# Load schedule of the closing stage (tables CLOSING and CLOSING_ALONE) in the fused two-layer graph attention kernel

A Trainium2 kernel in Tile, reviewed for correctness before it was run.

## The reference

~~~python
import numpy as np
import jax
import jax.numpy as jnp
def _softmax(x, axis=-1):
    return jax.nn.softmax(x, axis=axis)
def _gelu(x):
    return jax.nn.gelu(x, approximate=True)
def _silu(x):
    return jax.nn.silu(x)
def _sigmoid(x):
    return jax.nn.sigmoid(x)
def _layernorm(x, axis=-1, eps=1e-5):
    m = jnp.mean(x, axis=axis, keepdims=True)
    v = jnp.var(x, axis=axis, keepdims=True)
    return (x - m) / jnp.sqrt(v + eps)
def _scatter_add(tgt, idx, src, axis=0):
    return tgt.at[idx].add(src)
def _segment_sum(src, seg, n):
    return jax.ops.segment_sum(src, seg, n)
kernel_name = 'mk_adj_resnorm_d2_adj_256_610800'
def setup_inputs(seed: int = 0):
    np.random.seed(seed)
    _w = jnp.asarray
    def _rec_inputs():
        import jax
        import jax.numpy as jnp
        _gk = jax.random.key(seed)
        x = -0.0005207 + 1.001 * jax.random.normal(jax.random.fold_in(_gk, 1), (8, 2048, 256), jnp.float32)
        _a = jax.random.bernoulli(jax.random.fold_in(_gk, 2), 0.0078125, (2048, 2048))
        _a = jnp.logical_or(_a, jnp.swapaxes(_a, -1, -2))
        _a = jnp.logical_or(_a, jnp.eye(2048, dtype=bool))
        adj = _a.astype(jnp.int32)
        return x, adj
    x, adj = _rec_inputs()
    def _L0_gnn_setup():
        import jax, jax.numpy as jnp
        import numpy as np
        import math
        CHUNK = 256
        NUM_HEADS = 4
        EPS = 1e-05
        key = jax.random.key(seed)
        ks = jax.random.split(key, 12)
        B, N, F = (4, 2048, 256)
        x = jax.random.normal(ks[0], (B, N, F), dtype=jnp.float32)
        adj_matrix = jax.random.randint(ks[1], (N, N), 0, 2, dtype=jnp.int32)
        s = 1.0 / math.sqrt(F)
        Wq = jax.random.normal(ks[2], (F, F), dtype=jnp.float32) * s
        bq = jnp.zeros((F,), dtype=jnp.float32)
        Wk = jax.random.normal(ks[3], (F, F), dtype=jnp.float32) * s
        bk = jnp.zeros((F,), dtype=jnp.float32)
        Wv = jax.random.normal(ks[4], (F, F), dtype=jnp.float32) * s
        bv = jnp.zeros((F,), dtype=jnp.float32)
        Wo = jax.random.normal(ks[5], (F, F), dtype=jnp.float32) * s
        bo = jnp.zeros((F,), dtype=jnp.float32)
        gamma = jnp.ones((F,), dtype=jnp.float32)
        beta = jnp.zeros((F,), dtype=jnp.float32)
        return {'x': x, 'adj_matrix': adj_matrix, 'Wq': Wq, 'bq': bq, 'Wk': Wk, 'bk': bk, 'Wv': Wv, 'bv': bv, 'Wo': Wo, 'bo': bo, 'gamma': gamma, 'beta': beta}
    _L0_gnn_all = _L0_gnn_setup()
    _L0_gnn_in = {k: v for k, v in _L0_gnn_all.items() if k in ('Wq', 'bq', 'Wk', 'bk', 'Wv', 'bv', 'Wo', 'bo', 'gamma', 'beta', )}
    del _L0_gnn_all
    def _L1_gnn_setup():
        import jax, jax.numpy as jnp
        import numpy as np
        B, N, IN_F = (8, 1024, 256)
        N_H, D_F = (4, 64)
        NEG_SLOPE = 0.2
        key = jax.random.key(seed)
        k1, k2, k3, k4 = jax.random.split(key, 4)
        h = jax.random.normal(k1, (B, N, IN_F), dtype=jnp.float32)
        adj = jax.random.randint(k2, (N, N), 0, 2, dtype=jnp.int32)
        W = jax.random.normal(k3, (IN_F, N_H * D_F), dtype=jnp.float32) * IN_F ** (-0.5)
        a = jax.random.normal(k4, (N_H, 2 * D_F), dtype=jnp.float32) * D_F ** (-0.5)
        return {'h': h, 'adj': adj, 'W': W, 'a': a}
    _L1_gnn_all = _L1_gnn_setup()
    _L1_gnn_in = {k: v for k, v in _L1_gnn_all.items() if k in ('W', 'a', )}
    del _L1_gnn_all
    return {
        "x": x,
        "adj": adj,
        "L0_gnn_Wq": _L0_gnn_in["Wq"],
        "L0_gnn_bq": _L0_gnn_in["bq"],
        "L0_gnn_Wk": _L0_gnn_in["Wk"],
        "L0_gnn_bk": _L0_gnn_in["bk"],
        "L0_gnn_Wv": _L0_gnn_in["Wv"],
        "L0_gnn_bv": _L0_gnn_in["bv"],
        "L0_gnn_Wo": _L0_gnn_in["Wo"],
        "L0_gnn_bo": _L0_gnn_in["bo"],
        "L0_gnn_gamma": _L0_gnn_in["gamma"],
        "L0_gnn_beta": _L0_gnn_in["beta"],
        "L1_gnn_W": _L1_gnn_in["W"],
        "L1_gnn_a": _L1_gnn_in["a"],
    }
def reference(x, adj, L0_gnn_Wq, L0_gnn_bq, L0_gnn_Wk, L0_gnn_bk, L0_gnn_Wv, L0_gnn_bv, L0_gnn_Wo, L0_gnn_bo, L0_gnn_gamma, L0_gnn_beta, L1_gnn_W, L1_gnn_a):
    import jax
    import jax.numpy as jnp
    def _L0_gnn_ref(x, adj_matrix, Wq, bq, Wk, bk, Wv, bv, Wo, bo, gamma, beta):
        import jax, jax.numpy as jnp
        import numpy as np
        import math
        CHUNK = 256
        NUM_HEADS = 4
        EPS = 1e-05
        B, N, Fin = x.shape
        H = NUM_HEADS
        Dout = Wq.shape[0]
        Dh = Dout // H
        Nc = N // CHUNK
        q = (x @ Wq.T + bq).reshape(B, N, H, Dh).transpose(0, 2, 1, 3)
        k = (x @ Wk.T + bk).reshape(B, N, H, Dh).transpose(0, 2, 1, 3)
        v = (x @ Wv.T + bv).reshape(B, N, H, Dh).transpose(0, 2, 1, 3)
        kc = k.reshape(B, H, Nc, CHUNK, Dh)
        vc = v.reshape(B, H, Nc, CHUNK, Dh)
        scores = jnp.einsum('bhnd,bhjcd->bhnjc', q, kc) / jnp.sqrt(jnp.asarray(Dh, dtype=q.dtype))
        scores = jnp.clip(scores, -10.0, 10.0)
        mask = adj_matrix.reshape(N, Nc, CHUNK)[None, None]
        scores = jnp.where(mask == 0, jnp.asarray(-10.0, scores.dtype), scores)
        attn = jax.nn.softmax(scores, axis=-1)
        ctx = jnp.einsum('bhnjc,bhjcd->bhnd', attn, vc)
        ctx = ctx.transpose(0, 2, 1, 3).reshape(B, N, Dout)
        out = ctx @ Wo.T + bo
        out = out + x
        mu = jnp.mean(out, axis=-1, keepdims=True)
        var = jnp.mean(jnp.square(out - mu), axis=-1, keepdims=True)
        out = (out - mu) * jax.lax.rsqrt(var + EPS) * gamma + beta
        return out
    def _L1_gnn_ref(h, adj, W, a):
        import jax, jax.numpy as jnp
        import numpy as np
        B, N, IN_F = (8, 1024, 256)
        N_H, D_F = (4, 64)
        NEG_SLOPE = 0.2
        Wh = (h @ W).reshape(h.shape[0], h.shape[1], N_H, D_F)
        a_src, a_dst = (a[:, :D_F], a[:, D_F:])
        s_src = jnp.einsum('bnhd,hd->bnh', Wh, a_src)
        s_dst = jnp.einsum('bnhd,hd->bnh', Wh, a_dst)
        e = s_src[:, :, None, :] + s_dst[:, None, :, :]
        e = jnp.where(e > 0, e, NEG_SLOPE * e)
        mask = (adj != 0)[None, :, :, None]
        e = jnp.where(mask, e, -jnp.inf)
        alpha = jax.nn.softmax(e, axis=2)
        alpha = jnp.nan_to_num(alpha, nan=0.0)
        h_out = jnp.einsum('bijh,bjhd->bihd', alpha, Wh)
        h_out = h_out.reshape(h.shape[0], h.shape[1], N_H * D_F)
        return jax.nn.elu(h_out)
    x = _layernorm(x + _L0_gnn_ref(x, adj, L0_gnn_Wq, L0_gnn_bq, L0_gnn_Wk, L0_gnn_bk, L0_gnn_Wv, L0_gnn_bv, L0_gnn_Wo, L0_gnn_bo, L0_gnn_gamma, L0_gnn_beta), axis=-1)
    x = _layernorm(x + _L1_gnn_ref(x, adj, L1_gnn_W, L1_gnn_a), axis=-1)
    return x
~~~

## The kernel before

This version deadlocked:

~~~text
DeadlockException: Deadlock detected!
Tile x1g_12729 (needed by I-12730, InstDMACopy from kernel.py::671) is waiting for a slot of tag 'xb' of pool 'blocks' (bufs=2); all of that tag's slots are held by x1g_12298, x1g_12517.
Tile ps_12981 (needed by I-12982, InstMatmult from kernel.py::312) is waiting for a slot of tag 'psA0' of pool 'psA' (bufs=1); all of that tag's slots are held by ps_12972.
If the tiles on a line above must be live at the same time, raise bufs= for their tag or give some of them another tag.
  line 944, in kernel: with tile.TileContext(nc) as tc:
~~~

~~~python
from contextlib import ExitStack
import concourse.bass as bass
import concourse.tile as tile
from concourse import mybir
from concourse.masks import make_identity
from concourse._compat import with_exitstack
F32 = mybir.dt.float32
BF16 = mybir.dt.bfloat16
I32 = mybir.dt.int32
I8 = mybir.dt.int8
U8 = mybir.dt.uint8
AF = mybir.ActivationFunctionType
ALU = mybir.AluOpType
AX = mybir.AxisListType
P = 128
CH = 512
@with_exitstack
def adj_resnorm_kernel(
    ctx: ExitStack,
    tc: tile.TileContext,
    x: bass.AP,
    adj: bass.AP,
    wqT: bass.AP,
    bq: bass.AP,
    wkT: bass.AP,
    bk: bass.AP,
    wvT: bass.AP,
    bv: bass.AP,
    woT: bass.AP,
    bo: bass.AP,
    gamma: bass.AP,
    beta: bass.AP,
    w1: bass.AP,
    a_src: bass.AP,
    a_dst: bass.AP,
    out: bass.AP,
):
    nc = tc.nc
    B, N, F = x.shape
    H, D = a_src.shape
    NT = N // P
    NCH = N // CH
    KC = F // P
    HP = H // 2
    D1 = D + 1
    EPS = 1e-5
    SLOPE = 0.2
    CHUNK = 256
    NK = N // CHUNK
    KT = CHUNK // P
    QT = CH // P
    CLIP = 10.0 * 8.0
    FAR = 100.0
    BANKS = (6, 5, 5)
    assert D == 64 and KC == HP and 2 * D == P and sum(BANKS) == NT
    SQ = 32
    QS = HP * NK
    SLOTS = NCH * QS
    UNITS = [(m, h) for m in range(len(BANKS)) for h in range(H)]
    FIRST = [sum(BANKS[:m]) for m in range(len(BANKS))]
    TILES = len(UNITS) * NT
    STEP = TILES // SLOTS
    LATE = 16
    WIDE = max(BANKS)
    JG = 2
    PART = 2
    assert TILES == STEP * SLOTS == 3 * PART * SLOTS // 2 and NT % JG == 0
    assert LATE * STEP % NT == 0 and LATE % 2 == 0
    consts = ctx.enter_context(tc.tile_pool(name="consts", bufs=1))
    big = ctx.enter_context(tc.tile_pool(name="big", bufs=1))
    prp = ctx.enter_context(tc.tile_pool(name="prp", bufs=6))
    ep = ctx.enter_context(tc.tile_pool(name="ep", bufs=4))
    slabs = ctx.enter_context(tc.tile_pool(name="slabs", bufs=4))
    edges = ctx.enter_context(tc.tile_pool(name="edges", bufs=4))
    blocks = ctx.enter_context(tc.tile_pool(name="blocks", bufs=2))
    small = ctx.enter_context(tc.tile_pool(name="small", bufs=2))
    psA = ctx.enter_context(tc.tile_pool(name="psA", bufs=1, space=bass.MemoryType.PSUM))
    psC = ctx.enter_context(tc.tile_pool(name="psC", bufs=1, space=bass.MemoryType.PSUM))
    psL = ctx.enter_context(tc.tile_pool(name="psL", bufs=1, space=bass.MemoryType.PSUM))
    ctx.enter_context(
        tc.manual_schedule(
            engines={
                mybir.EngineType.PE,
                mybir.EngineType.Activation,
                mybir.EngineType.DVE,
                mybir.EngineType.Pool,
                mybir.EngineType.SP,
            }
        )
    )
    turn_of = [0]
    def two_banks(shape, name, dtype=F32):
        turn_of[0] = (turn_of[0] + 1) % 3
        return psA.tile(shape, dtype, tag=f"psA{turn_of[0]}", name=name)
    qT = big.tile([P, KC, N], F32, tag="qT", name="qT")
    kT = big.tile([P, KC, N], F32, tag="kT", name="kT")
    h1 = big.tile([P, NT, F], F32, tag="h1", name="h1")
    vaug = big.tile([P, NT, H, D1], F32, tag="vaug", name="vaug")
    clipD = [tc.dram_tile([P, NT, CH], I8, name=f"clipD{q}") for q in range(NCH)]
    edgeD = [tc.dram_tile([P, NT, n * P], U8, name=f"edgeD{m}") for m, n in enumerate(BANKS)]
    rowD = tc.dram_tile([B, H, N], F32, name="rowD")
    x1D = tc.dram_tile([B, N, F], F32, name="x1D")
    ctxD = tc.dram_tile([B, N, F], F32, name="ctxD")
    identb = consts.tile([P, P], BF16, tag="identb", name="identb")
    make_identity(nc, identb)
    identf = consts.tile([P, P], F32, tag="identf", name="identf")
    make_identity(nc, identf)
    def weights(ap, name):
        t = consts.tile([P, KC, F], F32, tag=name, name=name)
        nc.scalar.dma_start(out=t, in_=ap.rearrange("(c p) f -> p c f", p=P))
        return t
    def column(ap, name):
        t = consts.tile([P, KC], F32, tag=name, name=name)
        nc.scalar.dma_start(out=t, in_=ap.rearrange("(c p) -> p c", p=P))
        return t
    def row(ap, name):
        t = consts.tile([P, F], F32, tag=name, name=name)
        nc.scalar.dma_start(out=t, in_=ap.partition_broadcast(P))
        return t
    wk_sb = weights(wkT, "wk_sb")
    bk_sb = column(bk, "bk_sb")
    wv_sb = weights(wvT, "wv_sb")
    wq_sb = weights(wqT, "wq_sb")
    bq_sb = column(bq, "bq_sb")
    wo_sb = weights(woT, "wo_sb")
    bv_sb = column(bv, "bv_sb")
    bo_sb = row(bo, "bo_sb")
    gamma_sb = row(gamma, "gamma_sb")
    beta_sb = row(beta, "beta_sb")
    w1_sb = consts.tile([P, KC, F + 2 * H], F32, tag="w1_sb", name="w1_sb")
    nc.scalar.dma_start(out=w1_sb[:, :, :F], in_=w1.rearrange("(c p) f -> p c f", p=P))
    nhalf = consts.tile([P, QT], F32, tag="nhalf", name="nhalf")
    nc.gpsimd.memset(nhalf, -0.5)
    nc.gpsimd.memset(vaug[:, :, :, D:D1], 1.0)
    aa = []
    for a in (a_src, a_dst):
        a_sb = small.tile([P, F], F32, tag="acc", name="a_sb")
        nc.scalar.dma_start(out=a_sb, in_=a.rearrange("h d -> (h d)").partition_broadcast(P))
        aa.append(a_sb)
    def finish_constants():
        for k, a_sb in enumerate(aa):
            for c in range(KC):
                wa = small.tile([P, F], F32, tag="ee", name="wa")
                nc.vector.tensor_mul(wa, w1_sb[:, c, :F], a_sb)
                nc.vector.tensor_reduce(
                    w1_sb[:, c, F + k * H : F + (k + 1) * H],
                    wa.rearrange("p (h d) -> p h d", h=H),
                    AX.X,
                    ALU.add,
                )
        pb0 = two_banks([P, CH], "pb0")
        for c in range(KC):
            nc.tensor.matmul(
                pb0[:, :F],
                lhsT=bv_sb[:, c : c + 1].to_broadcast([P, P]),
                rhs=wo_sb[:, c, :],
                start=(c == 0),
                stop=(c == KC - 1),
            )
        nc.vector.scalar_tensor_tensor(
            bo_sb, pb0[:, :F], float(NK), bo_sb, op0=ALU.mult, op1=ALU.add
        )
        nc.vector.tensor_sub(beta_sb, beta_sb, bo_sb)
    every = tuple(range(QT))
    outgoing = []
    def send():
        while outgoing:
            outgoing.pop(0)()
    class Masks:
        def __init__(self):
            self.pieces = [
                (QT * q + u, m) for q in range(NCH) for m in range(len(BANKS)) for u in range(QT)
            ]
            self.raw, self.bits, self.done = [], [], []
            self.next = 0
        def step(self):
            send()
            if self.next < len(self.pieces):
                t, m = self.pieces[self.next]
                n, j0 = BANKS[m], FIRST[m]
                araw = ep.tile([P, WIDE * P], I32, tag="e", name="araw")
                nc.sync.dma_start(
                    out=araw[:, : n * P], in_=adj[t * P : (t + 1) * P, j0 * P : (j0 + n) * P]
                )
                self.raw.append((t, m, araw))
                self.next += 1
            if self.bits:
                t, m, ab = self.bits.pop(0)
                self.turn(t, m, ab)
            if len(self.raw) > 2 or (self.raw and self.next == len(self.pieces)):
                t, m, araw = self.raw.pop(0)
                w = BANKS[m] * P
                ab = small.tile([P, WIDE * P], BF16, tag="hh", name="ab")
                nc.vector.tensor_scalar(ab[:, :w], araw[:, :w], 0, None, ALU.not_equal)
                self.bits.append((t, m, ab))
        def left(self):
            return self.next < len(self.pieces) or self.raw or self.bits
        def turn(self, t, m, ab):
            n, j0 = BANKS[m], FIRST[m]
            pm = two_banks([P, WIDE, P], "pm", BF16)
            for k in range(n):
                nc.tensor.transpose(pm[:, k, :], ab[:, k * P : (k + 1) * P], identb)
            clip = small.tile([P, WIDE, P], I8, tag="ee", name="clip")
            nc.vector.tensor_scalar(clip[:, :n], pm[:, :n], 2 * CLIP, -CLIP, ALU.mult, ALU.add)
            edge = small.tile([P, WIDE, P], U8, tag="hp", name="edge")
            nc.scalar.copy(edge[:, :n], pm[:, :n])
            q, u = t // QT, t % QT
            mi = max(k for k in range(len(BANKS)) if FIRST[k] <= t)
            at = (t - FIRST[mi]) * P
            def stores():
                nc.sync.dma_start(
                    out=clipD[q][:, j0 : j0 + n, u * P : (u + 1) * P], in_=clip[:, :n]
                )
                nc.sync.dma_start(out=edgeD[mi][:, j0 : j0 + n, at : at + P], in_=edge[:, :n])
            outgoing.append(stores)
    def by_node(dram, b, g):
        return dram[b, g * CH : (g + 1) * CH, :].rearrange("(t p) f -> p t f", p=P)
    def load_x(b, g, name):
        t = blocks.tile([P, QT, F], F32, tag="xb", name=name)
        nc.sync.dma_start(out=t, in_=by_node(x, b, g))
        return t
    def load_squares(dst, src):
        for c in range(src.shape[1] // P):
            for a in range(P // SQ):
                f0 = c * P + a * SQ
                nc.sync.dma_start(
                    out=dst[a * SQ : (a + 1) * SQ, c, :].rearrange("r (k s) -> r k s", s=SQ),
                    in_=src[:, f0 : f0 + SQ].rearrange("(k r) s -> r k s", r=SQ),
                )
    def load_turned(dram, b, g, name):
        t = blocks.tile([P, KC, CH], F32, tag="xb", name=name)
        load_squares(t, dram[b, g * CH : (g + 1) * CH, :])
        return t
    def turned(t, name):
        dst = blocks.tile([P, KC, CH], F32, tag="xT", name=name)
        nc.vector.transpose(dst.rearrange("p c n -> p (c n)"), t.rearrange("p c n -> p (c n)"))
        return dst
    def transposed(src, name, copy=nc.scalar.copy):
        dst = blocks.tile([P, KC, CH], F32, tag="xT", name=name)
        pt = two_banks([P, KC, CH], "pt")
        for c in range(KC):
            for k in range(QT):
                nc.tensor.transpose(
                    pt[:, c, k * P : (k + 1) * P], src[:, k, c * P : (c + 1) * P], identf
                )
        copy(dst, pt)
        return dst
    def project(b, g):
        cols = slice(g * CH, (g + 1) * CH)
        st = {}
        def load():
            st["x"] = load_turned(x, b, g, "xp") if b else load_x(b, g, "xp")
        def turn():
            if b:
                st["xT"] = turned(st["x"], "xT")
            else:
                st["xT"] = transposed(st["x"], "xT", nc.vector.tensor_copy)
        def linear(dst, w, bias):
            pp = two_banks([P, KC, CH], "pp")
            for c in range(KC):
                for kc in range(KC):
                    nc.tensor.matmul(
                        pp[:, c, :],
                        lhsT=w[:, kc, c * P : (c + 1) * P],
                        rhs=st["xT"][:, kc, :],
                        start=(kc == 0),
                        stop=(kc == KC - 1),
                    )
            for c in range(KC):
                nc.scalar.activation(
                    dst[:, c, cols], pp[:, c, :], AF.Identity, bias=bias[:, c : c + 1]
                )
        def values():
            pv = two_banks([P, QT, F], "pv")
            for u in range(QT):
                for kc in range(KC):
                    nc.tensor.matmul(
                        pv[:, u, :],
                        lhsT=st["xT"][:, kc, u * P : (u + 1) * P],
                        rhs=wv_sb[:, kc, :],
                        start=(kc == 0),
                        stop=(kc == KC - 1),
                    )
            nc.scalar.copy(
                vaug[:, QT * g : QT * (g + 1), :, :D],
                pv.rearrange("p t (h d) -> p t h d", h=H),
            )
        return [
            load,
            turn,
            lambda: linear(kT, wk_sb, bk_sb),
            values,
            lambda: linear(qT, wq_sb, bq_sb),
        ]
    where = [(s // QS, s % QS // NK, s % NK) for s in range(SLOTS)]
    slab_of, probs, raws, accs = {}, {}, {}, {}
    def load_slab(s):
        q, hp, c = where[s]
        slab = slabs.tile([P, KT, CH], I8, tag="slab", name="slab")
        nc.sync.dma_start(out=slab, in_=clipD[q][:, KT * c : KT * (c + 1), :])
        slab_of[s] = slab
    scored = {}
    def scores(s):
        q, hp, c = where[s]
        cols = slice(q * CH, (q + 1) * CH)
        pss = []
        for u in range(KT):
            t = KT * c + u
            ps = two_banks([P, 2, CH], "ps")
            for k in range(2):
                rows = slice(k * D, (k + 1) * D)
                nc.tensor.matmul(
                    ps[:, k, :],
                    lhsT=kT[rows, hp, t * P : (t + 1) * P],
                    rhs=qT[rows, hp, cols],
                    start=True,
                    stop=True,
                )
            pss.append(ps)
        scored[s] = pss
    def clip(s):
        pss, slab = scored.pop(s), slab_of.pop(s)
        probs[s] = []
        for u in range(KT):
            pr = prp.tile([P, 2, CH], F32, tag="pr", name="pr")
            nc.vector.scalar_tensor_tensor(
                pr,
                pss[u],
                -CLIP,
                slab[:, u, :].unsqueeze(1).to_broadcast([P, 2, CH]),
                op0=ALU.max,
                op1=ALU.min,
            )
            probs[s].append(pr)
    def exps(s, u):
        pr = probs[s][u]
        nc.scalar.activation(pr, pr, AF.Exp, scale=0.125)
    def product(s, k, alone):
        q, hp, c = where[s]
        if k == 0:
            raws[s] = small.tile([P, 2, QT, D1], F32, tag="raw", name="raw")
        pool, tag = (psL, "psL") if alone and k else (psC, "psC")
        pc = pool.tile([P, QT, D1], F32, tag=tag, name="pc")
        for i in range(QT):
            for u in range(KT):
                for z in range(2):
                    nc.tensor.matmul(
                        pc[z * D : (z + 1) * D, i, :],
                        lhsT=probs[s][u][:, k, i * P + z * D : i * P + (z + 1) * D],
                        rhs=vaug[:, KT * c + u, 2 * hp + k, :],
                        start=(u == 0),
                        stop=(u == KT - 1),
                    )
        nc.scalar.copy(raws[s][:, k], pc)
    def normalize(s):
        q, hp, c = where[s]
        raw = raws.pop(s)
        del probs[s]
        rd = small.tile([P, 2, QT, 1], F32, tag="rd", name="rd")
        nc.vector.reciprocal(rd, raw[:, :, :, D:D1])
        if c == 0:
            accs[q, hp] = small.tile([P, QT, 2, D], F32, tag="acc", name="acc")
        accv = accs[q, hp].rearrange("p t k d -> p k t d")
        part = accv
        if c:
            part = small.tile([P, 2, QT, D], F32, tag="part", name="part", bufs=1)
        nc.gpsimd.tensor_mul(part, raw[:, :, :, :D], rd.to_broadcast([P, 2, QT, D]))
        if c:
            nc.gpsimd.tensor_add(accv, accv, part)
    sums = {}
    def send_context(b, q, hp):
        acc = accs.pop((q, hp))
        cols = slice(hp * P, (hp + 1) * P)
        nc.scalar.dma_start(
            out=by_node(ctxD, b, q)[:, :, cols], in_=acc.rearrange("p t k d -> p t (k d)")
        )
    def load_context(b, q, hp):
        t = small.tile([P, 1, CH], F32, tag="ctx", name="ctx", bufs=1)
        load_squares(t, ctxD[b, q * CH : (q + 1) * CH, hp * P : (hp + 1) * P])
        sums[q, hp] = t
    def turn_context(q, hp):
        nc.vector.transpose(qT[:, hp, q * CH : (q + 1) * CH], sums.pop((q, hp))[:, 0, :])
    def context(q, hp):
        acc = accs.pop((q, hp))
        pt = two_banks([P, CH], "pt")
        for i in range(QT):
            nc.tensor.transpose(
                pt[:, i * P : (i + 1) * P], acc[:, i].rearrange("p k d -> p (k d)"), identf
            )
        nc.scalar.copy(qT[:, hp, q * CH : (q + 1) * CH], pt)
    class Norm:
        def __init__(self, src, name):
            self.src, self.name = src, name
            self.mv = small.tile([P, QT, 2], F32, tag="mv", name="mv_" + name)
        def stats(self, ks):
            sts = []
            for k in ks:
                st = small.tile([P, 6], F32, tag="st", name="st_" + self.name, bufs=4)
                nc.vector.bn_stats(st, self.src[:, k, :])
                sts.append(st)
            for k, st in zip(ks, sts):
                nc.vector.bn_aggr(self.mv[:, k, :], st)
            if ks[-1] == QT - 1:
                self.rs = small.tile([P, QT], F32, tag="rs", name="rs_" + self.name)
                self.off = small.tile([P, QT], F32, tag="off", name="off_" + self.name)
                nc.vector.tensor_scalar(self.rs, self.mv[:, :, 1], EPS, None, ALU.add)
                nc.vector.tensor_scalar(self.off, self.mv[:, :, 0], -1.0, None, ALU.mult)
                nc.gpsimd.tensor_tensor(self.rs, self.rs, nhalf, ALU.pow)
                nc.gpsimd.tensor_mul(self.off, self.off, self.rs)
        def apply(self, dst):
            for k in range(QT):
                nc.scalar.activation(
                    dst[:, k, :],
                    self.src[:, k, :],
                    AF.Identity,
                    bias=self.off[:, k : k + 1],
                    scale=self.rs[:, k : k + 1],
                )
    class Between:
        def __init__(self, b, g, sd, waug):
            self.b, self.g, self.sd, self.waug = b, g, sd, waug
            self.r = load_x(b, g, "xg")
            self.y = blocks.tile([P, QT, F], F32, tag="y", name="y", bufs=1)
        def bias(self):
            row = bo_sb.unsqueeze(1).to_broadcast([P, QT, F])
            nc.vector.tensor_add(self.r, self.r, row)
        def shift(self):
            row = beta_sb.unsqueeze(1).to_broadcast([P, QT, F])
            nc.vector.tensor_add(self.r, self.r, row)
        def output(self, us):
            n = len(us)
            if n == QT:
                po = two_banks([P, QT, F], "po")
            else:
                po = two_banks([P, 2, F], "po")
            for k, u in enumerate(us):
                t = QT * self.g + u
                for c in range(KC):
                    nc.tensor.matmul(
                        po[:, k, :],
                        lhsT=qT[:, c, t * P : (t + 1) * P],
                        rhs=wo_sb[:, c, :],
                        start=(c == 0),
                        stop=(c == KC - 1),
                    )
            self.po = po
        def add(self, us):
            here = slice(us[0], us[0] + len(us))
            nc.vector.tensor_add(self.y[:, here, :], self.po, self.r[:, here, :])
            if us[0] == 0:
                self.a = Norm(self.y, "a")
        def scale(self):
            row = gamma_sb.unsqueeze(1).to_broadcast([P, QT, F])
            nc.vector.tensor_mul(self.y, self.y, row)
        def again(self):
            nc.vector.tensor_add(self.y, self.y, self.r)
            self.b2 = Norm(self.y, "b")
        def finish(self):
            self.b2.apply(self.y)
            nc.scalar.dma_start(out=by_node(x1D, self.b, self.g), in_=self.y)
        def load(self):
            self.t = load_turned(x1D, self.b, self.g, "x1t")
        def turn(self):
            self.x1T = turned(self.t, "x1T")
        def turn_all(self):
            self.x1T = transposed(self.y, "x1T")
        def values(self, us):
            n, t = len(us), QT * self.g + us[0]
            if n == 1:
                pw = two_banks([P, 1, CH], "pw")
            else:
                pw = two_banks([P, 2, CH], "pw")
            for k, u in enumerate(us):
                for c in range(KC):
                    nc.tensor.matmul(
                        pw[:, k, : F + 2 * H],
                        lhsT=self.x1T[:, c, u * P : (u + 1) * P],
                        rhs=w1_sb[:, c, :],
                        start=(c == 0),
                        stop=(c == KC - 1),
                    )
            nc.scalar.copy(
                self.waug[:, t : t + n, :, :D],
                pw[:, :, :F].rearrange("p k (h d) -> p k h d", h=H),
            )
            nc.scalar.copy(
                self.sd[:, :, t : t + n], pw[:, :, F : F + 2 * H].rearrange("p k x -> p x k")
            )
    FIRST_OF = {4: lambda o: o.add(every)}
    BESIDE = {
        1: [lambda o: o.bias()],
        5: [lambda o: o.a.stats((0, 1))],
        6: [lambda o: o.a.stats((2, 3)), lambda o: o.shift()],
        8: [lambda o: o.scale()],
        9: [lambda o: o.again(), lambda o: o.b2.stats((0, 1))],
        10: [lambda o: o.b2.stats((2, 3))],
        15: [lambda o: o.turn()],
    }
    BEHIND = {
        3: lambda o: o.output(every),
        7: lambda o: o.a.apply(o.y),
        11: lambda o: o.finish(),
        13: lambda o: o.load(),
        15: lambda o: o.values((0, 1)),
    }
    AFTER = {1: lambda o: o.values((2, 3))}
    def factors(b, sd, waug):
        s, d = sd[:, :H, :], sd[:, H:, :]
        top = small.tile([P, H], F32, tag="top", name="top")
        topb = top.unsqueeze(2).to_broadcast([P, H, NT])
        ed = small.tile([P, H, NT], F32, tag="ed", name="ed", bufs=1)
        gd = small.tile([P, H, NT], F32, tag="gd", name="gd")
        st = {}
        def most():
            nc.vector.tensor_reduce(top, d, AX.X, ALU.max)
            pt = two_banks([P, CH], "pt")
            nc.tensor.transpose(pt[:H, :P], top, identf)
            st["most"] = small.tile([H, 1], F32, tag="most", name="most")
            nc.vector.tensor_reduce(st["most"], pt[:H, :P], AX.X, ALU.max)
        def spread():
            pb = two_banks([P, CH], "pb")
            nc.tensor.matmul(
                pb[:, :H],
                lhsT=st["most"].to_broadcast([H, P]),
                rhs=identf[:H, :H],
                start=True,
                stop=True,
            )
            nc.vector.tensor_copy(top, pb[:, :H])
            nc.vector.tensor_add(s, s, topb)
            nc.vector.tensor_scalar(s, s, FAR, None, ALU.min)
            nc.scalar.activation(s, s, AF.Exp, scale=1.0 - SLOPE)
            nc.vector.tensor_sub(d, d, topb)
            nc.vector.tensor_scalar(d, d, -FAR, None, ALU.max)
            nc.scalar.activation(ed, d, AF.Exp)
            nc.scalar.activation(gd, d, AF.Exp, scale=SLOPE - 1.0)
        def rows():
            pr = two_banks([P, CH], "pr1")
            nc.tensor.transpose(pr[: H * NT, :P], s.rearrange("p h t -> p (h t)"), identf)
            flat = small.tile([H * NT, P], F32, tag="flat", name="flat", bufs=1)
            nc.scalar.copy(flat, pr[: H * NT, :P])
            nc.scalar.dma_start(out=rowD[b].rearrange("h (t p) -> (h t) p", p=P), in_=flat)
            nc.gpsimd.tensor_copy(waug[:, :, :, D], ed.rearrange("p h t -> p t h"))
            for h in range(H):
                nc.gpsimd.tensor_mul(
                    waug[:, :, h, :D],
                    waug[:, :, h, :D],
                    ed[:, h, :].unsqueeze(2).to_broadcast([P, NT, D]),
                )
        return gd, [most, spread, rows]
    class Layer1:
        def __init__(self, b, gd, waug):
            self.b, self.gd, self.waug = b, gd, waug
            self.made = self.used = 0
            self.rows, self.edge, self.e = {}, {}, {}
            self.tail = []
            self.load_edge(0)
            self.load_edge(1)
            self.load_row(0)
        def load_row(self, n):
            if n < len(UNITS):
                m, h = UNITS[n]
                srow = small.tile([P, WIDE * P], F32, tag="srow", name="srow")
                i0, w = FIRST[m] * P, BANKS[m] * P
                nc.sync.dma_start(
                    out=srow[:, :w], in_=rowD[self.b, h, i0 : i0 + w].partition_broadcast(P)
                )
                self.rows[n] = srow
        def load_edge(self, k):
            n, jg = k // (NT // JG), k % (NT // JG)
            if n < len(UNITS):
                m, _ = UNITS[n]
                et = edges.tile([P, JG, WIDE * P], U8, tag="et", name="et")
                w = BANKS[m] * P
                nc.sync.dma_start(
                    out=et[:, :, :w], in_=edgeD[m][:, jg * JG : (jg + 1) * JG, :]
                )
                self.edge[k] = et
        def make(self):
            if self.made == TILES:
                return
            k = self.made
            n, j = k // NT, k % NT
            m, h = UNITS[n]
            if j == NT // 2:
                self.load_row(n + 1)
            if j % JG == 0:
                self.load_edge(k // JG + 2)
            w = BANKS[m] * P
            e = ep.tile([P, WIDE * P], F32, tag="e", name="e")
            nc.vector.scalar_tensor_tensor(
                e[:, :w],
                self.rows[n][:, :w],
                self.gd[:, h, j : j + 1],
                self.edge[k // JG][:, j % JG, :w],
                op0=ALU.max,
                op1=ALU.mult,
            )
            self.e[k] = e
            self.made += 1
        def use(self):
            k = self.used
            n, j = k // NT, k % NT
            m, h = UNITS[n]
            if j == 0:
                self.pa = psL.tile([P, CH], F32, tag="psL", name="pa")
            e = self.e.pop(k)
            for i in range(BANKS[m]):
                for z in range(2):
                    nc.tensor.matmul(
                        self.pa[z * D : (z + 1) * D, i * D1 : (i + 1) * D1],
                        lhsT=e[:, i * P + z * D : i * P + (z + 1) * D],
                        rhs=self.waug[:, j, h, :],
                        start=(j == 0 and i == 0),
                        stop=(j == NT - 1 and i == BANKS[m] - 1),
                        skip_group_check=True,
                    )
            self.used += 1
            if j == NT - 1:
                self.tail.append(self.close(n, self.pa))
                next(self.tail[-1])
        def rest(self, steps):
            for _ in range(steps):
                if self.tail and next(self.tail[0], None) is None:
                    self.tail.pop(0)
        def close(self, u, pa):
            m, h = UNITS[u]
            n = BANKS[m]
            hh = small.tile([P, n, D1], F32, tag="hh", name="hh")
            nc.scalar.copy(hh, pa[:, : n * D1].rearrange("p (k d) -> p k d", k=n))
            yield 1
            dn = small.tile([P, n, 1], F32, tag="dn", name="dn")
            nc.vector.tensor_scalar(dn, hh[:, :, D:D1], 1e-30, None, ALU.max)
            nc.vector.reciprocal(dn, dn)
            yield 1
            for k in range(n):
                nc.scalar.activation(hh[:, k, :D], hh[:, k, :D], AF.Copy, scale=dn[:, k, :])
            yield 1
            ee = small.tile([P, n, D], F32, tag="ee", name="ee")
            nc.scalar.activation(ee, hh[:, :, :D], AF.Exp)
            hp = small.tile([P, n, D], F32, tag="hp", name="hp")
            nc.scalar.activation(hp, hh[:, :, :D], AF.Relu)
            yield 1
            nc.vector.scalar_tensor_tensor(
                h1[:, FIRST[m] : FIRST[m] + n, h * D : (h + 1) * D],
                ee,
                1.0,
                hp,
                op0=ALU.min,
                op1=ALU.add,
            )
        def part(self, ahead):
            self.rest(1)
            for k in range(max(ahead, 1)):
                if k < ahead:
                    for _ in range(PART):
                        self.make()
                if k == 0:
                    for _ in range(PART):
                        self.use()
        def step(self):
            self.rest(1)
            for _ in range(STEP):
                self.make()
                self.use()
    class Close:
        def __init__(self, b, g):
            self.b, self.g = b, g
            self.h = h1[:, QT * g : QT * (g + 1), :]
            self.x = blocks.tile([P, QT, F], F32, tag="xb", name="x1g")
            nc.sync.dma_start(out=self.x, in_=by_node(x1D, b, g))
        def add(self):
            nc.vector.tensor_add(self.h, self.h, self.x)
            self.n = Norm(self.h, "c")
        def finish(self):
            self.n.apply(self.x)
            outgoing.append(
                lambda: nc.sync.dma_start(out=by_node(out, self.b, self.g), in_=self.x)
            )
    class Closing:
        def __init__(self, b, table):
            self.b, self.table, self.of = b, table, {}
        def do(self, s, beside=True, behind=True):
            for g, step in self.table.get(s, ()):
                if step == "load" and behind:
                    self.of[g] = Close(self.b, g)
                elif step == "finish" and behind:
                    self.of[g].finish()
                elif step == "add" and beside:
                    self.of[g].add()
                elif step == "stats" and beside:
                    self.of[g].n.stats((0, 1, 2, 3))
    masks = Masks()
    groups = [project(0, g) for g in range(NCH)]
    groups[0][0]()
    groups[1][0]()
    for _ in range(2):
        masks.step()
    groups[0][1]()
    for g in range(NCH):
        _, _, keys, values, queries = groups[g]
        keys()
        masks.step()
        values()
        masks.step()
        if g + 1 < NCH:
            groups[g + 1][1]()
        if g + 2 < NCH:
            groups[g + 2][0]()
        queries()
        masks.step()
        if g == 1:
            finish_constants()
    CLOSING = {
        -1: [(0, "load")],
        0: [(0, "add"), (1, "load")],
        1: [(0, "stats")],
        2: [(0, "finish")],
        3: [(1, "add"), (2, "load")],
        4: [(1, "stats")],
        5: [(1, "finish")],
        7: [(2, "add"), (3, "load")],
        8: [(2, "stats")],
        10: [(2, "finish")],
        11: [(3, "add")],
        12: [(3, "stats")],
        13: [(3, "finish")],
    }
    CLOSING_ALONE = {
        -1: [(0, "load"), (1, "load")],
        1: [(0, "add")],
        2: [(0, "stats"), (1, "add")],
        3: [(1, "stats")],
        4: [(0, "finish"), (2, "load")],
        5: [(1, "finish"), (3, "load")],
        7: [(2, "add")],
        8: [(2, "stats"), (3, "add")],
        9: [(3, "stats")],
        10: [(2, "finish")],
        11: [(3, "finish")],
    }
    ENDING = {
        25: [(0, "load")],
        28: [(0, "add")],
        29: [(0, "stats")],
        31: [(0, "finish")],
        46: [(1, "load")],
        49: [(1, "add")],
        50: [(1, "stats")],
        52: [(1, "finish")],
        SLOTS - 1: [(2, "load"), (3, "load")],
        SLOTS: [(2, "add"), (2, "stats"), (3, "add"), (3, "stats"), (2, "finish"), (3, "finish")],
    }
    lower = None
    for b in range(B):
        waug = blocks.tile([P, NT, H, D1], F32, tag="waug", name="waug")
        sd = small.tile([P, 2 * H, NT], F32, tag="sd", name="sd", bufs=1)
        if b == 0:
            for s in range(4):
                load_slab(s)
            for s in range(2):
                scores(s)
                clip(s)
                for u in range(KT):
                    exps(s, u)
        if lower:
            for _ in range(PART):
                lower.make()
        closing = Closing(b - 2, CLOSING) if b > 1 else None
        if closing:
            closing.do(-1)
        group = None
        for s in range(0, SLOTS, 2):
            q, hp, c = where[s]
            i = s % QS
            more = s + 2 < SLOTS
            alone = not lower or (b + 1 == B and s >= SLOTS - LATE)
            send()
            for k in (4, 5):
                if s + k < SLOTS:
                    load_slab(s + k)
            if i == 0:
                before = group
                group = Between(b, q - 1, sd, waug) if q else None
            if s == SLOTS - 4 and b + 1 < B:
                turns = [project(b + 1, g) for g in range(NCH)]
                turns[0].pop(0)()
            if s:
                normalize(s - 1)
            if group and i in FIRST_OF:
                FIRST_OF[i](group)
            def others(s):
                i = s % QS
                if i == 3 and q:
                    turn_context(q - 1, 1)
                if i == QS // 2 + 3:
                    turn_context(q, 0)
                if group:
                    for step in BESIDE.get(i, ()):
                        step(group)
                elif closing:
                    closing.do(s, behind=False)
            def layer1(ahead):
                if not lower:
                    if ahead and masks.left():
                        masks.step()
                elif not alone:
                    lower.part(ahead)
            if more:
                scores(s + 2)
                scores(s + 3)
                clip(s + 2)
            elif b + 1 < B:
                turns[0].pop(0)()
            others(s)
            product(s, 0, alone)
            if more:
                for u in range(KT):
                    exps(s + 2, u)
            layer1(2)
            product(s, 1, alone)
            if i == 0 and q:
                send_context(b, q - 1, 1)
            if i == QS // 2:
                send_context(b, q, 0)
            if not lower:
                normalize(s)
                if more:
                    clip(s + 3)
                others(s + 1)
            layer1(0)
            if lower:
                normalize(s)
                if more:
                    clip(s + 3)
                others(s + 1)
            product(s + 1, 0, alone)
            if more:
                for u in range(KT):
                    exps(s + 3, u)
            layer1(1)
            product(s + 1, 1, alone)
            for i in (i, i + 1):
                if before and i in AFTER:
                    AFTER[i](before)
                if group and i in BEHIND:
                    BEHIND[i](group)
                elif closing and not q:
                    closing.do(s - s % QS + i, beside=False)
            if i == 1 and q:
                load_context(b, q - 1, 1)
            if i == QS // 2 + 1:
                load_context(b, q, 0)
        normalize(SLOTS - 1)
        send()
        before = group
        gd, fs = factors(b, sd, waug)
        group = None
        def begin():
            nonlocal group
            group = Between(b, NCH - 1, sd, waug)
        def ctx():
            context(NCH - 1, 1)
        steps = [
            lambda: group.bias(),
            lambda: group.output(every),
            lambda: group.add(every),
            lambda: (group.shift(), group.a.stats(every)),
            lambda: group.a.apply(group.y),
            lambda: (group.scale(), group.again(), group.b2.stats(every)),
            lambda: group.finish(),
            lambda: group.turn_all(),
            lambda: group.values((0, 1)),
            lambda: group.values((2, 3)),
        ]
        if b + 1 < B:
            (k0, v0, q0), (l1, t1, k1, v1, q1), (l2, t2, k2, v2, q2), (l3, t3, k3, v3, q3) = turns
            rest = [lambda: lower.rest(1)] if lower else []
            order = [begin, *rest, l1, *rest, lambda: before.values((2, 3)), *rest, ctx, *rest, k0]
            order += [steps[0], t1, steps[1], v0, steps[2], steps[3], l2, k1, steps[4], q0]
            order += [steps[5], v1, t2, l3, steps[6], q1, steps[7], k2, steps[8], steps[9], t3, v2]
            order += [lambda: [load_slab(s) for s in range(4)], fs[0], q2, fs[1], k3, fs[2], v3]
            order += [lambda: scores(0), lambda: clip(0), q3]
            order += [lambda: [exps(0, u) for u in range(KT)], lambda: scores(1), lambda: clip(1)]
            order += [lambda: [exps(1, u) for u in range(KT)]]
        else:
            step = lower.step
            order = [begin, lambda: before.values((2, 3)), steps[0], step, ctx, step, steps[1], step]
            order += [steps[2], step, steps[3], step, steps[4], step, steps[5], step, steps[6], step]
            order += [steps[7], step, steps[8], step, steps[9], step, fs[0], step, fs[1], step, fs[2]]
            order += [step, step, step, lambda: lower.rest(4)]
            assert sum(p is step for p in order) == LATE
        for piece in order:
            send()
            piece()
        send()
        lower = Layer1(b, gd, waug)
    closing, ending = Closing(B - 2, CLOSING_ALONE), Closing(B - 1, ENDING)
    closing.do(-1)
    for _ in range(STEP):
        lower.make()
    for s in range(SLOTS + 1):
        send()
        if s < SLOTS:
            lower.step()
        else:
            lower.rest(4)
        closing.do(s)
        ending.do(s)
    send()
def kernel(**inputs):
    import numpy as np
    import concourse.bacc as bacc
    from concourse.bass_utils import run_bass_kernel_spmd
    def pick(name):
        return np.asarray(inputs[name])
    D = pick("L1_gnn_a").shape[1] // 2
    given = {
        "x": pick("x"),
        "adj": pick("adj"),
        "wqT": pick("L0_gnn_Wq").T,
        "bq": pick("L0_gnn_bq"),
        "wkT": pick("L0_gnn_Wk").T,
        "bk": pick("L0_gnn_bk"),
        "wvT": pick("L0_gnn_Wv").T,
        "bv": pick("L0_gnn_bv"),
        "woT": pick("L0_gnn_Wo").T,
        "bo": pick("L0_gnn_bo"),
        "gamma": pick("L0_gnn_gamma"),
        "beta": pick("L0_gnn_beta"),
        "w1": pick("L1_gnn_W"),
        "a_src": pick("L1_gnn_a")[:, :D],
        "a_dst": pick("L1_gnn_a")[:, D:],
    }
    nc = bacc.Bacc("TRN2", target_bir_lowering=False, num_devices=1)
    arrays, args = {}, []
    for name, a in given.items():
        a = np.ascontiguousarray(a)
        arrays[f"in_{name}_dram"] = a
        args.append(
            nc.dram_tensor(f"in_{name}_dram", a.shape, mybir.dt.from_np(a.dtype), kind="ExternalInput").ap()
        )
    o = nc.dram_tensor("out_0_dram", given["x"].shape, F32, kind="ExternalOutput").ap()
    with tile.TileContext(nc) as tc:
        adj_resnorm_kernel(tc, *args, o)
    r = run_bass_kernel_spmd(nc, [arrays], core_ids=[0])
    return r.results[0]["out_0_dram"]
~~~

## The change

The closing stage reloads x1 blocks into the two-slot `xb` tag, adds the second layer's result, normalizes and stores through the deferred `outgoing` list. The edit moves the loads of blocks 2 and 3 to steps that follow the `send()` which issues the earlier block's store. Every load on the SP queue then finds a slot whose last reader is already queued ahead of it. The arithmetic and the rest of the pipeline stay as they were.

~~~diff
--- before.py
+++ after.py
@@ -715,10 +715,10 @@
         -1: [(0, "load")],
         0: [(0, "add"), (1, "load")],
         1: [(0, "stats")],
         2: [(0, "finish")],
-        3: [(1, "add"), (2, "load")],
-        4: [(1, "stats")],
+        3: [(1, "add")],
+        4: [(1, "stats"), (2, "load")],
         5: [(1, "finish")],
         7: [(2, "add"), (3, "load")],
         8: [(2, "stats")],
         10: [(2, "finish")],
@@ -730,10 +730,11 @@
         -1: [(0, "load"), (1, "load")],
         1: [(0, "add")],
         2: [(0, "stats"), (1, "add")],
         3: [(1, "stats")],
-        4: [(0, "finish"), (2, "load")],
-        5: [(1, "finish"), (3, "load")],
+        4: [(0, "finish")],
+        5: [(1, "finish"), (2, "load")],
+        6: [(3, "load")],
         7: [(2, "add")],
         8: [(2, "stats"), (3, "add")],
         9: [(3, "stats")],
         10: [(2, "finish")],
~~~

## The check

The check is the build for the chip, then a run in the instruction-level simulator with its race detector on. The run must end, and the outputs must be finite and agree with the reference within bounds. The ways it can end:

A. it passes
B. a data race: two accesses to the same memory (SBUF, PSUM or DRAM) that nothing orders, a PSUM bank conflict among them
C. a semaphore race: a wait that different increments can meet, or an increment or clear that is not ordered with a wait and can change what the wait sees
D. deadlock or hang: instructions wait on each other for ever, whether the build finds the cycle, the simulator stops, or the run times out
E. NaN or inf turns up in an output or on the way
F. wrong values: finite, but they differ from the reference by more than the check allows
G. a read of memory that was never written or still holds another tile's data, or an access out of bounds
H. the build refuses the kernel: no space, an operand or instruction that the hardware rules do not allow, or a check of the builder such as low-precision accumulation
I. the chip stops the program with an error

## The review, before the run

**The old cycle.** In CLOSING, block 0 finishes in iteration s=2 and its store only enters `outgoing`. The load of block 2 was issued later in that same iteration on the same SP queue. It waited for a slot that only the store behind it could free.

**`xb` slots, CLOSING.**
- Block 0's store leaves at the `send()` that opens s=4, and block 2 loads at the end of s=4.
- Block 1 finishes at step 5 (iteration s=4) and its store leaves at s=6. Block 3 loads at step 7, the end of s=6.
- Blocks 2 and 3 are stored at s=12 and s=14, before `Between` takes a slot at s=16. Safe.

**`xb` slots, CLOSING_ALONE and ENDING.**
- Store 0 is sent at s=5 and load 2 follows. Store 1 is sent at s=6 and load 3 follows.
- Stores 2 and 3 leave at s=11 and s=12, before ENDING's load at 25. ENDING's two loads at 63 find blocks sent at 32 and 53. Safe.

**Use after load.** Block 2 is added at 7 in both tables. Block 3 is added at 11 in CLOSING and at 8 in CLOSING_ALONE. All come after their loads.

**`h1` reuse.** The lower layer's first write of rows 0..5 comes in iteration s=6 (s=9 in the last loop). Blocks 0 and 1 finish by step 5. Safe.

**Other slots.**
- At most two `Norm` objects are live for `mv`, `rs` and `off`.
- `e` is at most 4 ahead with 4 bufs. `et` holds 3 of 4 and `srow` 2 of 2.
- `psL` is free when `alone` begins at s=48, because 144 uses are exactly 9 units.

**PSUM.** In `use`, only `j == 0 and i == 0` starts, once per 64-partition half. The later columns find their bits clear and overwrite, which agrees with the zero-region rule on the Trainium skill's PSUM page. The groups in `product` close before the next one starts in the same quadrants.

**Numerics.** ELU+1 is absorbed by the layernorm. The max/exp factoring of the leaky softmax is right. Matmuls are fp32.

**Least trusted: mask stores against slab loads in batch 0.** The old build never reached the simulator, so this order is untested. Counting `Masks.step`:
- Step 3 first fills `bits`, through `len(self.raw) > 2`. Step n therefore turns piece n-4.
- The prologue runs 2 + 3·4 = 14 steps, so pieces 0..10 are turned. Piece 10's store leaves at the `send()` of s=0.
- Right after that `send()`, `for k in (4, 5)` issues `load_slab(4)` and `load_slab(5)`.
- Slab 5 has c=5 and reads `clipD[0][:, 10:12, :]`. With `BANKS = (6, 5, 5)`, tile 11 belongs to m=2, which is pieces 8..11.
- Piece 11 is (t=3, m=2) and writes `clipD[0][:, 11:16, 384:512]`. It is turned at step 15, inside `layer1(2)` of s=0, and stored at step 16.

SP keeps program order, so the load of slab 5 runs before that store. It reads `clipD[0][:, 11, 384:512]` unwritten. Dependency tracking does not help, because the later store is only a write after a read.

Slabs 0..4 need pieces 0..7 and are safe. In general 11+s pieces are sent at the top of s. At s=2, 13 are sent and 12 needed; at s=12, 23 and 16; at s=16, 27 and 24. Only slab 5 is short, by one piece.

**Effect.** The slab is int8, so leftover bytes cannot be NaN. Any byte other than a strongly negative one, such as -1, 0 or 127, unmasks 128 keys that should mostly sit at -80. Batch 0, queries 384..511, heads 0 and 1, then get a nearly averaged chunk 5. That is an output error of roughly 0.1 on 128 rows, finite and far above fp32 noise. A simulator that tracked unwritten DRAM bytes would report the read itself first. A loose aggregate bound could let it through.

Chances: A 27%, B 2%, C 1%, D 4%, E 4%, F 40%, G 20%, H 1%, I 1%.

Forecast: F

## The result

The version read memory that it had not written, or went out of bounds.

~~~text
RuntimeError: Attempt to read data for DRAM tensor clipD0_96 accessed memory that's partially uninitialized
~~~

## The repair

A later version passed the same check. Against the failing version:

~~~diff
--- before.py
+++ after.py
@@ -709,6 +709,8 @@
             groups[g + 2][0]()
         queries()
         masks.step()
+        if g in (1, 2):
+            masks.step()
         if g == 1:
             finish_constants()
     CLOSING = {
~~~

## Why

**The lines.** `clipD[q]` comes from `tc.dram_tile` and is filled only by `stores()` in `Masks.turn`. It is read only by `load_slab`, through `clipD[q][:, KT * c : KT * (c + 1), :]`. Every engine is under `tc.manual_schedule`, and both transfers go out on `nc.sync`, so code order decides which is issued first.

**The count.** A call of `Masks.step` sends the pending stores, loads a piece, turns a piece from `bits`, and then moves one piece into `bits` if `len(self.raw) > 2`. That test first holds in call 3. Call n therefore turns piece n-4 (from 0), and that piece's store leaves at the next `send()`.

The prologue makes 2 calls in the `range(2)` loop and 3 for each of the 4 groups, 14 in all. Pieces 0 to 10 have been turned. The store of piece 10 leaves at the `send()` that opens s=0 of batch 0.

Directly after it, `for k in (4, 5)` issues `load_slab(4)` and `load_slab(5)`. Slab 5 has q=0, hp=0, c=5 and reads `clipD[0][:, 10:12, :]`. With `BANKS = (6, 5, 5)`, key tile 11 starts bank m=2, which for q=0 is pieces 8 to 11.

Piece 11 is t=3, m=2 and writes `clipD[0][:, 11:16, 384:512]`. It is turned only in call 15, inside `layer1(2)` of that trip. When slab 5 is loaded, columns 384 to 511 of tile 11 have never been written, while the rest of the slab has. That is the reported "partially uninitialized" read of `clipD0_96`. Dependency tracking cannot help, since in code the store follows the load and is only a write after a read.

At the top of trip s, 11+s pieces have been sent (up to all 48). Only s=0 is short: it needs 12 and has 11.

**The change under review.** It moved loads in `CLOSING` and `CLOSING_ALONE` and did not touch the mask lines, which are the same in both versions. The earlier version ended in a build deadlock, so this older fault could not show. The deadlock message no longer appears, and the later version keeps the moved loads and passes. They have nothing to do with the failure.

**The repair.** `if g in (1, 2):` with a further `masks.step()` raises the prologue to 16 calls. Call 15 turns piece 11, and the `send()` at the head of call 16 issues its store. Call 16 turns piece 12, which leaves at the `send()` of s=0. Piece 11's store now stands before `load_slab(5)` in code and on the queue, and the load depends on it as an ordinary read after write.

This cures the fault: the mask data is produced earlier, and nothing is filled merely to quiet the tool. By the count, one extra call would be enough, because piece 11 would then leave at the `send()` of s=0 (not run). The second call gives one piece of margin. The `finish_constants()` lines in the diff are context only.

**Not settled.** The message gives the tensor, not the slab or the bytes. Slab 5 follows from the count, which finds no other short load. The run stopped at the read, so the wrong values it would have produced were not measured.

## On a chip

Yes by the code: the DMA would copy whatever bytes lie in that part of DRAM, and the mask of 128 keys by 128 queries for two heads of batch 0 would be leftover data, with nothing in the code to signal it. The size of the error depends on those bytes, and nothing shown says what they hold; a previous run's identical mask could even hide the fault.

## The review in hindsight

The review named the cause exactly: 14 prologue calls, pieces 0 to 10 turned, slab 5 one piece short, `clipD[0][:, 11, 384:512]` unwritten. It then chose F, and gave G only 20%.

What went wrong is the weighing under Effect, which opens with "The slab is int8, so leftover bytes cannot be NaN." That sentence is true, but it asks what the bytes would do later, and the forecast built on it assumes the simulator lets the read go through. The following remark, "A simulator that tracked unwritten DRAM bytes would report the read itself first", already held the answer but was treated as a side case.

The code settled more than the review used. `clipD` is made by `tc.dram_tile`, and `stores()` is its only writer, so when slab 5 was loaded at s=0 nothing in that run had yet written those bytes. That is a read of unwritten memory whatever the dtype, and it happens before any output is compared. Once the count was closed, 27% for a pass was also too high.

Its account of the closing tables, that the moved loads no longer wait on a later store, is borne out by the end of the deadlock and by the repaired version.

## What to carry to other kernels

When a producer runs as a software pipeline into a DRAM scratch tensor, count how many pieces have been issued, lag and deferred stores included, at each load, and compare with the highest piece that load touches. Look hardest at the first trips and at loads that straddle a boundary between pieces, such as a two-tile slab over the 6/5/5 banks. After a build deadlock is cured, review the unchanged code too, since the build that deadlocked ran none of it. A read of a scratch region with no earlier writer is an uninitialised read, even in an integer type that cannot hold NaN.
